# A change to a kernel

A Trainium2 kernel in raw Bass. Each change is traced through the code before it is run; then its result is given, and at the end why.

## The inputs

From the reference program:

~~~python
kernel_name = 'mk_adj_preln_d2_adj_r2_8a39d0'
~~~

The reference program's inputs, by name, type and shape:

~~~text
x: float32 [32, 256, 256]
adj: int32 [32, 256, 256]
L0_gnn_attn_w: float32 [3, 512]
L0_gnn_attn_b: float32 [3]
L0_gnn_W1: float32 [3, 256, 1024]
L0_gnn_b1: float32 [3, 1024]
L0_gnn_W2: float32 [3, 1024, 256]
L0_gnn_b2: float32 [3, 256]
L0_gnn_g1: float32 [3, 256]
L0_gnn_beta1: float32 [3, 256]
L0_gnn_g2: float32 [3, 256]
L0_gnn_beta2: float32 [3, 256]
L1_gnn_W: float32 [256, 256]
L1_gnn_a: float32 [512, 1]
~~~

## The kernel

This version passes the check below.

~~~python
import concourse.bass as bass
from concourse import mybir
from contextlib import ExitStack
def gnn_adjacency_kernel(nc, x, adj, vectors, attn_b, w1, b1, w2, w_out, a_out, neg_mask, out):
    F32 = mybir.dt.float32
    F32R = mybir.dt.float32r
    BF16 = mybir.dt.bfloat16
    I32 = mybir.dt.int32
    ALU = mybir.AluOpType
    ACT = mybir.ActivationFunctionType
    AX = mybir.AxisListType
    P = 128
    BATCH, N, D = x.shape
    LAYERS, HIDDEN = w1.shape[0], w1.shape[2]
    GRAPHS = 2
    GROUPS = BATCH // GRAPHS
    NB = N // P
    KB = D // P
    TILES = GRAPHS * NB
    FB = HIDDEN // P
    TOK = TILES * P
    UNITS = LAYERS * GROUPS
    EPS = 1e-5
    SLOPE = 0.2
    TOP = 16
    DMA = 16
    VEC = ("w_src", "w_dst", "gamma1", "beta1", "b2", "gamma2", "beta2")
    NV = len(VEC)
    x_rows = x.rearrange("b n d -> (b n) d")
    adj_rows = adj.rearrange("b n d -> (b n) d")
    out_rows = out.rearrange("b n d -> (b n) d")
    def dram_group(rows, g):
        return rows[bass.ds(g * TOK, TOK), :].rearrange("(c p) d -> p c d", p=P)
    ctx = ExitStack()
    with ctx:
        def sb(name, shape, dt):
            return ctx.enter_context(nc.sbuf_tensor(name, shape, dt))
        def sem(name):
            return ctx.enter_context(nc.semaphore(name))
        state = sb("state", [P, GROUPS, TILES, D], F32)
        w1_hi = sb("w1_hi", [P, KB, HIDDEN], F32R)
        w1_lo = sb("w1_lo", [P, KB, HIDDEN], F32R)
        w2_hi = sb("w2_hi", [P, FB, D], F32R)
        w2_lo = sb("w2_lo", [P, FB, D], F32R)
        w_raw = sb("w_raw", [P, 2, 1024], F32)
        vec = sb("vec", [P, LAYERS, NV, D], F32)
        mask = sb("mask", [P, 2, TILES, N], BF16)
        prob = sb("prob", [P, TILES, N], F32)
        x_hi = sb("x_hi", [P, TILES, D], F32R)
        x_lo = sb("x_lo", [P, TILES, D], F32R)
        pt_hi = sb("pt_hi", [P, GRAPHS, NB, N], F32R)
        pt_lo = sb("pt_lo", [P, GRAPHS, NB, N], F32R)
        h = sb("h", [P, TILES, D], F32)
        h_bias = sb("h_bias", [P, 2, TILES, D], F32)
        ht_hi = sb("ht_hi", [P, KB, TOK], F32R)
        ht_lo = sb("ht_lo", [P, KB, TOK], F32R)
        g_raw = sb("g_raw", [P, 2, TOK], F32)
        gt_hi = sb("gt_hi", [P, FB, TOK], F32R)
        gt_lo = sb("gt_lo", [P, FB, TOK], F32R)
        ident = sb("ident", [P, P], F32)
        ident_r = sb("ident_r", [P, P], F32R)
        neg_diag = sb("neg_diag", [P, P], BF16)
        b1_col = sb("b1_col", [P, LAYERS * FB], F32)
        ab_col = sb("ab_col", [P, LAYERS], F32)
        src_dst = sb("src_dst", [P, 2, TILES], F32)
        src_b = sb("src_b", [P, TILES], F32)
        dst_hi = sb("dst_hi", [P, TILES], F32R)
        dst_lo = sb("dst_lo", [P, TILES], F32R)
        neg_max = sb("neg_max", [P, TILES], F32)
        row_sum = sb("row_sum", [P, TILES], F32)
        row_inv = sb("row_inv", [P, TILES], F32)
        neg_inv = sb("neg_inv", [P, TILES], F32)
        stats = sb("stats", [P, TILES, 6], F32)
        mean_var = sb("mean_var", [P, TILES, 2], F32)
        var_eps = sb("var_eps", [P, TILES], F32)
        rstd = sb("rstd", [P, TILES], F32)
        minus_half = sb("minus_half", [P, TILES], F32)
        top8 = sb("top8", [P, TILES, 8], F32)
        next8 = sb("next8", [P, TILES, 8], F32)
        mask_dram = nc.dram_tensor("mask_store", [GROUPS, P, TILES * N], BF16, kind="Internal").ap()
        z_ps = ctx.enter_context(nc.psum_tensor("z_ps", [P, 2, TOK], F32))
        y_ps = ctx.enter_context(nc.psum_tensor("y_ps", [P, TILES, D], F32))
        s_ps = ctx.enter_context(nc.psum_tensor("s_ps", [P, TILES, D], F32))
        t_ps = ctx.enter_context(nc.psum_tensor("t_ps", [P, 2, TOK], F32))
        wh_hi = [gt_hi[:, 2 * i:2 * i + 2, :].rearrange("p f (c d) -> p (f c) d", d=D)
                 for i in range(2)]
        wh_lo = [gt_lo[:, 2 * i:2 * i + 2, :].rearrange("p f (c d) -> p (f c) d", d=D)
                 for i in range(2)]
        elu = [vec[:, 1 + i, 0:TILES, :] for i in range(2)]
        wh_unused = vec[:, 0, 2:2 + TILES, :].bitcast(BF16).rearrange("p c (s n) -> p c s n", s=2)
        agg_ps = z_ps[:, :, :].rearrange("p b (c d) -> p (b c) d", d=D)
        wo_hi, wo_lo = w1_hi[:, 0, :], w1_lo[:, 0, :]
        const_loaded = sem("const_loaded")
        const_set = sem("const_set")
        ident_set = sem("ident_set")
        x_loaded = [sem(f"x_loaded{i}") for i in range(2)]
        adj_loaded = [sem(f"adj_loaded{i}") for i in range(2)]
        adj_eye = sem("adj_eye")
        mask_made = sem("mask_made")
        mask_stored = sem("mask_stored")
        in_normed = sem("in_normed")
        x_ready = sem("x_ready")
        w_loaded = [sem(f"w_loaded{i}") for i in range(2)]
        w_hi_done = sem("w_hi_done")
        w_split = sem("w_split")
        mask_loaded = sem("mask_loaded")
        node_scores = sem("node_scores")
        src_done = sem("src_done")
        dst_hi_done = sem("dst_hi_done")
        dst_done = sem("dst_done")
        x_hi_done = sem("x_hi_done")
        x_split = sem("x_split")
        scores_done = sem("scores_done")
        edges_done = sem("edges_done")
        leaky_done = sem("leaky_done")
        max_done = sem("max_done")
        exp_done = sem("exp_done")
        inv_done = sem("inv_done")
        neg_inv_done = sem("neg_inv_done")
        pt_done = sem("pt_done")
        pt_hi_done = sem("pt_hi_done")
        pt_split = sem("pt_split")
        agg_done = sem("agg_done")
        res1_done = sem("res1_done")
        stats_done = sem("stats_done")
        aggr_done = sem("aggr_done")
        eps_done = sem("eps_done")
        rstd_done = sem("rstd_done")
        norm1_done = sem("norm1_done")
        gamma1_done = sem("gamma1_done")
        h_done = sem("h_done")
        h_bias_done = sem("h_bias_done")
        ht_done = sem("ht_done")
        ht_hi_done = sem("ht_hi_done")
        ht_split = sem("ht_split")
        z_done = sem("z_done")
        g_done = sem("g_done")
        g_hi_done = sem("g_hi_done")
        g_split = sem("g_split")
        y_done = sem("y_done")
        res2_done = sem("res2_done")
        norm2_done = sem("norm2_done")
        gamma2_done = sem("gamma2_done")
        xin_loaded = [sem(f"xin_loaded{i}") for i in range(2)]
        adj2_loaded = [sem(f"adj2_loaded{i}") for i in range(2)]
        wo_loaded = sem("wo_loaded")
        wo_hi_done = sem("wo_hi_done")
        wo_split = sem("wo_split")
        x1_done = sem("x1_done")
        norm3_done = sem("norm3_done")
        mask3_done = sem("mask3_done")
        wh_done = sem("wh_done")
        wh_hi_done = sem("wh_hi_done")
        top8_done = sem("top8_done")
        replaced = sem("replaced")
        next8_done = sem("next8_done")
        kept_done = sem("kept_done")
        neg_part = sem("neg_part")
        pos_part = sem("pos_part")
        elu_exp = sem("elu_exp")
        elu_done = sem("elu_done")
        out_ready = sem("out_ready")
        out_stored = [sem(f"out_stored{i}") for i in range(2)]
        block = ctx.enter_context(nc.Block())
        def final_steps(eng, step):
            step(0, 0)
            with eng.Fori(0, GROUPS // 2 - 1) as i:
                step(2 * i + 1, 1)
                step(2 * i + 2, 0)
            step(GROUPS - 1, 1)
        def wait_alone(eng, semaphore, count):
            eng.wait_ge(semaphore, count)
            eng.nop(nofuse=True)
        CHUNKS = 4
        NORMS_IN = GROUPS
        def norm1_index(u):
            return NORMS_IN + (0 if isinstance(u, int) and u == 0 else 2 * u - 1)
        def norm2_index(t):
            last = isinstance(t, int) and t == UNITS - 1
            return NORMS_IN + 2 * t + (1 if last else 2)
        def norm3_index(d):
            return NORMS_IN + 2 * UNITS + d
        def weight_chunk(hi, k):
            w1_part, w2_part = (w1_hi, w2_hi) if hi else (w1_lo, w2_lo)
            if k < 2:
                return w1_part[:, k, :]
            return w2_part[:, (k - 2) * 4:(k - 1) * 4, :].rearrange("p f d -> p (f d)")
        @block.sync
        def _(sp):
            sp.dma_start(ident[:, :], neg_mask[:, 0:P]).then_inc(const_loaded, DMA)
            sp.dma_start(g_raw[:, 0, 0:P], neg_mask[:, P:2 * P]).then_inc(const_loaded, DMA)
            sp.dma_start(b1_col[:, :], b1).then_inc(const_loaded, DMA)
            sp.dma_start(ab_col[:, :], attn_b.partition_broadcast(P)).then_inc(const_loaded, DMA)
            sp.dma_start(vec[:, :, :, :].rearrange("p l v d -> p (l v d)"),
                         vectors.partition_broadcast(P)).then_inc(const_loaded, DMA)
            def load_group(g, slot):
                sp.dma_start(state[:, bass.ds(g, 1), :, :].rearrange("p g c d -> p (g c) d"),
                             dram_group(x_rows, g)).then_inc(x_loaded[slot], DMA)
                sp.dma_start(h_bias[:, slot, :, :].bitcast(I32),
                             dram_group(adj_rows, g)).then_inc(adj_loaded[slot], DMA)
            def store_mask(g, slot):
                wait_alone(sp, mask_made, g + 1)
                sp.dma_start(mask_dram[bass.ds(g, 1), :, :].rearrange("g p n -> (g p) n"),
                             mask[:, slot, :, :].rearrange("p c n -> p (c n)")
                             ).then_inc(mask_stored, DMA)
                wait_alone(sp, mask_stored, DMA * (g + 1))
            load_group(0, 0)
            load_group(1, 1)
            with sp.Fori(0, GROUPS // 2 - 1) as i:
                for slot in range(2):
                    g = 2 * i + slot
                    store_mask(g, slot)
                    load_group(g + 2, slot)
            for slot in range(2):
                store_mask(GROUPS - 2 + slot, slot)
            def load_mask(u):
                slot = u % 2
                g = u % GROUPS
                if not (isinstance(u, int) and u == 0):
                    wait_alone(sp, mask_loaded, DMA * u)
                if not (isinstance(u, int) and u < 2):
                    wait_alone(sp, scores_done, u - 1)
                sp.dma_start(mask[:, bass.ds(slot, 1), :, :].rearrange("p s c n -> p (s c n)"),
                             mask_dram[bass.ds(g, 1), :, :].rearrange("g p n -> (g p) n")
                             ).then_inc(mask_loaded, DMA)
            def load_weights(l, k):
                if k < 2:
                    src = w1[bass.ds(l, 1), k * P:(k + 1) * P, :].rearrange("l p n -> (l p) n")
                    dst = w_raw[:, k % 2, :]
                else:
                    f0 = (k - 2) * 4
                    src = w2[bass.ds(l, 1), f0 * P:(f0 + 4) * P, :].rearrange(
                        "l (f p) d -> p (l f) d", p=P)
                    dst = w_raw[:, k % 2, :].rearrange("p (f d) -> p f d", f=4)
                if not (isinstance(l, int) and l == 0 and k < 2):
                    wait_alone(sp, w_split, CHUNKS * l + k - 1)
                sp.dma_start(dst, src).then_inc(w_loaded[k % 2], DMA)
            def layer_loads(l, units):
                load_weights(l, 2)
                load_weights(l, 3)
                with sp.Fori(0, units) as g:
                    load_mask(l * GROUPS + g + 3)
            load_mask(0)
            load_mask(1)
            load_weights(0, 0)
            load_weights(0, 1)
            load_mask(2)
            with sp.Fori(0, LAYERS - 1) as l:
                layer_loads(l, GROUPS)
                load_weights(l + 1, 0)
                load_weights(l + 1, 1)
            layer_loads(LAYERS - 1, GROUPS - 3)
            wait_alone(sp, g_split, FB * UNITS)
            sp.dma_start(g_raw[:, 0, :].rearrange("p (k d) -> p k d", k=KB),
                         w_out.rearrange("(k p) d -> p k d", p=P)).then_inc(wo_loaded, DMA)
            wait_alone(sp, x_ready, GROUPS + UNITS)
            sp.dma_start(vec[:, 0, 0:2, :].rearrange("p v d -> p (v d)"),
                         a_out.partition_broadcast(P)).then_inc(wo_loaded, DMA)
            def load_again(d, slot):
                if isinstance(d, int) and d < 2:
                    wait_alone(sp, w_split, CHUNKS * LAYERS)
                    wait_alone(sp, res2_done, 2 * UNITS)
                else:
                    wait_alone(sp, x1_done, d - 1)
                    wait_alone(sp, mask3_done, d - 1)
                sp.dma_start(w_raw[:, slot, :].rearrange("p (c d) -> p c d", c=TILES),
                             dram_group(x_rows, d)).then_inc(xin_loaded[slot], DMA)
                sp.dma_start(h_bias[:, slot, :, :].bitcast(I32),
                             dram_group(adj_rows, d)).then_inc(adj2_loaded[slot], DMA)
            def store_out(d, slot):
                wait_alone(sp, out_ready, d + 1)
                sp.dma_start(dram_group(out_rows, d),
                             state[:, bass.ds(d, 1), :, :].rearrange("p g c d -> p (g c) d")
                             ).then_inc(out_stored[slot], DMA)
            load_again(0, 0)
            load_again(1, 1)
            load_again(2, 0)
            with sp.Fori(0, GROUPS // 2 - 2) as i:
                for slot in range(2):
                    store_out(2 * i + slot, slot)
                    load_again(2 * i + slot + 3, 1 - slot)
            store_out(GROUPS - 4, 0)
            load_again(GROUPS - 1, 1)
            for d in range(GROUPS - 3, GROUPS):
                store_out(d, d % 2)
            for slot in range(2):
                sp.wait_ge(out_stored[slot], DMA * (GROUPS // 2))
        @block.gpsimd
        def _(pool):
            nc.gpsimd.memset(minus_half[:, :], -0.5).then_inc(const_set, 1)
            pool.wait_ge(const_set, 1)
            def root(n):
                wait_alone(pool, aggr_done, n + 1)
                nc.gpsimd.tensor_scalar(var_eps[:, :], mean_var[:, :, 1], EPS, None, ALU.add
                                        ).then_inc(eps_done, 1)
                wait_alone(pool, eps_done, n + 1)
                nc.gpsimd.tensor_tensor(rstd[:, :], var_eps[:, :], minus_half[:, :], ALU.pow
                                        ).then_inc(rstd_done, 1)
            def row(l, name, tiles=TILES):
                return vec[:, bass.ds(l, 1), VEC.index(name), :].to_broadcast([P, tiles, D])
            def unit_state(u):
                return state[:, bass.ds(u % GROUPS, 1), :, :].rearrange("p g c d -> p (g c) d")
            def attend(u):
                wait_alone(pool, x_ready, u + 1)
                if not (isinstance(u, int) and u == 0):
                    wait_alone(pool, agg_done, u)
                nc.gpsimd.tensor_copy(x_hi[:, :, :], unit_state(u)).then_inc(x_hi_done, 1)
            def gather_scale(l, u):
                root(norm1_index(u))
                wait_alone(pool, norm1_done, u + 1)
                nc.gpsimd.tensor_tensor(h[:, :, :], h[:, :, :], row(l, "gamma1"), ALU.mult
                                        ).then_inc(gamma1_done, 1)
                wait_alone(pool, gamma1_done, u + 1)
                nc.gpsimd.tensor_tensor(h[:, :, :], h[:, :, :], row(l, "beta1"), ALU.add
                                        ).then_inc(h_done, 1)
            def gather_bias(l, u):
                wait_alone(pool, h_done, u + 1)
                nc.gpsimd.tensor_tensor(
                    h_bias[:, bass.ds(u % 2, 1), :, :].rearrange("p s c d -> p (s c) d"),
                    h[:, :, :], row(l, "b2"), ALU.add).then_inc(h_bias_done, 1)
            def feed_scale(l, t):
                root(norm2_index(t))
                wait_alone(pool, norm2_done, t + 1)
                nc.gpsimd.tensor_tensor(unit_state(t), unit_state(t), row(l, "gamma2"), ALU.mult
                                        ).then_inc(gamma2_done, 1)
                wait_alone(pool, gamma2_done, t + 1)
                nc.gpsimd.tensor_tensor(unit_state(t), unit_state(t), row(l, "beta2"), ALU.add
                                        ).then_inc(x_ready, 1)
            def step(l, t, l_next=None, l_after=None):
                if l_next is not None:
                    gather_scale(l_next, t + 1)
                if l_after is not None:
                    attend(t + 2)
                if l_next is not None:
                    gather_bias(l_next, t + 1)
                feed_scale(l, t)
            with pool.Fori(0, GROUPS) as g:
                root(g)
            attend(0)
            gather_scale(0, 0)
            gather_bias(0, 0)
            attend(1)
            with pool.Fori(0, LAYERS - 1) as l:
                with pool.Fori(0, GROUPS) as g:
                    t = l * GROUPS + g
                    step(l, t, (t + 1) // GROUPS, (t + 2) // GROUPS)
            last, t0 = LAYERS - 1, (LAYERS - 1) * GROUPS
            with pool.Fori(0, GROUPS - 2) as g:
                step(last, t0 + g, last, last)
            step(last, UNITS - 2, last)
            step(last, UNITS - 1)
            def add_input(d, slot, k):
                wait_alone(pool, xin_loaded[slot], DMA * (k + 1))
                nc.gpsimd.tensor_tensor(unit_state(d), unit_state(d),
                                        w_raw[:, slot, :].rearrange("p (c d) -> p c d", c=TILES),
                                        ALU.add).then_inc(x1_done, 1)
            def final_mask(d, slot, k):
                wait_alone(pool, adj2_loaded[slot], DMA * (k + 1))
                wait_alone(pool, scores_done, UNITS + d - 1)
                nc.gpsimd.tensor_scalar(mask[:, slot, :, :], h_bias[:, slot, :, :].bitcast(I32),
                                        0.0, 1.0, ALU.is_gt, ALU.subtract).then_inc(mask3_done, 1)
            def add_result(d, slot):
                wait_alone(pool, elu_done, d + 1)
                nc.gpsimd.tensor_tensor(unit_state(d), unit_state(d), elu[slot], ALU.add
                                        ).then_inc(out_ready, 1)
            def final_step(k, p):
                last = isinstance(k, int) and k == GROUPS - 1
                if not last:
                    root(norm3_index(k + 1))
                    final_mask(k + 1, 1 - p, (k + 1) // 2)
                if not (isinstance(k, int) and k == 0):
                    add_result(k - 1, 1 - p)
                if not (isinstance(k, int) and k + 2 >= GROUPS):
                    add_input(k + 2, p, (k + 2) // 2)
            add_input(0, 0, 0)
            root(norm3_index(0))
            final_mask(0, 0, 0)
            add_input(1, 1, 0)
            final_step(0, 0)
            with pool.Fori(0, GROUPS // 2 - 2) as i:
                final_step(2 * i + 1, 1)
                final_step(2 * i + 2, 0)
            final_step(GROUPS - 3, 1)
            final_step(GROUPS - 2, 0)
            final_step(GROUPS - 1, 1)
            add_result(GROUPS - 1, 1)
        @block.scalar
        def _(act):
            def unit_state(u):
                return state[:, bass.ds(u % GROUPS, 1), :, :].rearrange("p g c d -> p (g c d)")
            with act.Fori(0, GROUPS) as g:
                act.wait_ge(in_normed, g + 1)
                nc.scalar.activation(unit_state(g), unit_state(g), ACT.Relu).then_inc(x_ready, 1)
            def edge_scores(u):
                act.wait_ge(scores_done, u + 1)
                act.wait_ge(src_done, u + 1)
                if not (isinstance(u, int) and u == 0):
                    act.wait_ge(pt_done, u)
                for c in range(TILES):
                    ins = nc.scalar.activation(prob[:, c, :], s_ps[:, c, :], ACT.Identity,
                                               bias=src_b[:, c:c + 1])
                ins.then_inc(edges_done, 1)
            def exps(u):
                act.wait_ge(max_done, u + 1)
                for c in range(TILES):
                    ins = nc.scalar.activation(prob[:, c, :], prob[:, c, :], ACT.Exp,
                                               bias=neg_max[:, c:c + 1],
                                               accum_out=row_sum[:, c:c + 1])
                ins.then_inc(exp_done, 1)
            def transposed_hi(u):
                if not (isinstance(u, int) and u == 0):
                    act.wait_ge(agg_done, u)
                act.wait_ge(pt_done, u + 1)
                for b in range(GRAPHS):
                    nc.scalar.activation(pt_hi[:, b, :, :].rearrange("p j i -> p (j i)"),
                                         t_ps[:, b, :], ACT.Copy).then_inc(pt_hi_done, 1)
            def h_hi(v, func=ACT.Copy, base=0):
                if not base:
                    if not (isinstance(v, int) and v == 0):
                        act.wait_ge(z_done, FB * v)
                act.wait_ge(ht_done, v + base + 1)
                for k in range(KB):
                    nc.scalar.activation(ht_hi[:, k, :], t_ps[:, k, :], func).then_inc(ht_hi_done, 1)
            def gelu(l, t, f):
                act.wait_ge(z_done, FB * t + f + 1)
                if f >= 2:
                    act.wait_ge(g_split, FB * t + f - 1)
                nc.scalar.activation(g_raw[:, f % 2, :], z_ps[:, f % 2, :], ACT.Gelu,
                                     bias=b1_col[:, bass.ds(l * FB + f, 1)]).then_inc(g_done, 1)
                act.wait_ge(g_done, FB * t + f + 1)
                nc.scalar.activation(gt_hi[:, f, :], g_raw[:, f % 2, :], ACT.Copy
                                     ).then_inc(g_hi_done, 1)
            def split_weights(l):
                for k in range(CHUNKS):
                    act.wait_ge(w_loaded[k % 2], DMA * (2 * l + k // 2 + 1))
                    nc.scalar.activation(weight_chunk(True, k), w_raw[:, k % 2, :], ACT.Copy
                                         ).then_inc(w_hi_done, 1)
            def step(l, t, gathers=True, attends=True):
                for f in range(FB):
                    if f == 2 and gathers:
                        transposed_hi(t + 1)
                    gelu(l, t, f)
                if attends:
                    edge_scores(t + 2)
                    exps(t + 2)
                if gathers:
                    h_hi(t + 1)
            edge_scores(0)
            exps(0)
            transposed_hi(0)
            h_hi(0)
            edge_scores(1)
            exps(1)
            with act.Fori(0, LAYERS - 1) as l:
                split_weights(l)
                with act.Fori(0, GROUPS) as g:
                    step(l, l * GROUPS + g)
            last, t0 = LAYERS - 1, (LAYERS - 1) * GROUPS
            split_weights(last)
            with act.Fori(0, GROUPS - 2) as g:
                step(last, t0 + g)
            step(last, UNITS - 2, attends=False)
            step(last, UNITS - 1, gathers=False, attends=False)
            act.wait_ge(wo_loaded, 2 * DMA)
            nc.scalar.activation(wo_hi[:, 0:KB * D], g_raw[:, 0, :], ACT.Copy
                                 ).then_inc(wo_hi_done, 1)
            def project_hi(d, p):
                for b in range(2):
                    act.wait_ge(wh_done, 2 * d + b + 1)
                    nc.scalar.activation(wh_hi[p][:, 2 * b:2 * b + 2, :],
                                         y_ps[:, 2 * b:2 * b + 2, :], ACT.Copy
                                         ).then_inc(wh_hi_done, 1)
            def elu_parts(d, p):
                act.wait_ge(agg_done, UNITS + d + 1)
                act.wait_ge(neg_inv_done, d + 1)
                if not (isinstance(d, int) and d < 2):
                    act.wait_ge(out_ready, d - 1)
                for c in range(TILES):
                    nc.scalar.activation(elu[p][:, c, :], agg_ps[:, c, :], ACT.Relu,
                                         scale=neg_inv[:, c:c + 1]).then_inc(neg_part, 1)
                for c in range(TILES):
                    ins = nc.scalar.activation(agg_ps[:, c, :], agg_ps[:, c, :], ACT.Relu,
                                               scale=row_inv[:, c:c + 1])
                ins.then_inc(pos_part, 1)
                act.wait_ge(neg_part, TILES * (d + 1))
                nc.scalar.activation(elu[p], elu[p], ACT.Exp, scale=-1.0).then_inc(elu_exp, 1)
            def final_step(k, p):
                exps(UNITS + k)
                if not (isinstance(k, int) and k == GROUPS - 1):
                    h_hi(k + 1, ACT.Relu, UNITS)
                    project_hi(k + 1, 1 - p)
                transposed_hi(UNITS + k)
                if not (isinstance(k, int) and k == GROUPS - 1):
                    edge_scores(UNITS + k + 1)
                elu_parts(k, p)
            h_hi(0, ACT.Relu, UNITS)
            project_hi(0, 0)
            edge_scores(UNITS)
            final_steps(act, final_step)
        @block.tensor
        def _(pe):
            def split_product(out_ap, pairs, first=True, last=True):
                for n, (l_hi, l_lo, r_hi, r_lo) in enumerate(pairs):
                    nc.tensor.matmul(out_ap, l_hi, r_hi, start=(first and n == 0), stop=False)
                    nc.tensor.matmul(out_ap, l_hi, r_lo, start=False, stop=False)
                    ins = nc.tensor.matmul(out_ap, l_lo, r_hi, start=False,
                                           stop=(last and n == len(pairs) - 1))
                return ins
            def scores(u, slot=None):
                if slot is None:
                    pe.wait_ge(mask_loaded, DMA * (u + 1))
                    slot = u % 2
                pe.wait_ge(dst_done, u + 1)
                for c in range(TILES):
                    first = c // NB * NB
                    nc.tensor.matmul(s_ps[:, c, :], neg_diag[:, :],
                                     mask[:, bass.ds(slot, 1), c, :].rearrange("p s n -> p (s n)"),
                                     start=True, stop=False)
                    for j in range(NB):
                        cols = s_ps[:, c, j * P:(j + 1) * P]
                        for part in (dst_hi, dst_lo):
                            ins = nc.tensor.matmul(
                                cols, part[:, first + j:first + j + 1].to_broadcast([P, P]),
                                ident_r[:, :], start=False,
                                stop=(part is dst_lo and j == NB - 1))
                ins.then_inc(scores_done, 1)
            def transpose_prob(u, ready):
                pe.wait_ge(ready[0], ready[1])
                for b in range(GRAPHS):
                    for j in range(NB):
                        for i in range(NB):
                            at = j * N + i * P
                            ins = nc.tensor.transpose(t_ps[:, b, at:at + P],
                                                      prob[:, b * NB + i, j * P:(j + 1) * P],
                                                      ident[:, :])
                ins.then_inc(pt_done, 1)
            def aggregate(u, to=s_ps, feat_hi=x_hi, feat_lo=x_lo):
                pe.wait_ge(pt_split, GRAPHS * (u + 1))
                pe.wait_ge(x_split, u + 1)
                for b in range(GRAPHS):
                    for i in range(NB):
                        at = slice(i * P, (i + 1) * P)
                        ins = split_product(to[:, b * NB + i, :],
                                            [(pt_hi[:, b, j, at], pt_lo[:, b, j, at],
                                              feat_hi[:, b * NB + j, :], feat_lo[:, b * NB + j, :])
                                             for j in range(NB)])
                ins.then_inc(agg_done, 1)
            def transpose_h(ready):
                pe.wait_ge(ready[0], ready[1])
                for k in range(KB):
                    for c in range(TILES):
                        ins = nc.tensor.transpose(t_ps[:, k, c * P:(c + 1) * P],
                                                  h[:, c, k * P:(k + 1) * P], ident[:, :])
                ins.then_inc(ht_done, 1)
            def expand(t, f):
                if f == 0:
                    pe.wait_ge(ht_split, KB * (t + 1))
                if f >= 2:
                    pe.wait_ge(g_done, FB * t + f - 1)
                at = slice(f * P, (f + 1) * P)
                split_product(z_ps[:, f % 2, :],
                              [(w1_hi[:, k, at], w1_lo[:, k, at], ht_hi[:, k, :], ht_lo[:, k, :])
                               for k in range(KB)]).then_inc(z_done, 1)
            def contract(t, c):
                at = slice(c * P, (c + 1) * P)
                for f in range(FB):
                    if c == 0:
                        pe.wait_ge(g_split, FB * t + f + 1)
                    pairs = [(gt_hi[:, f, at], gt_lo[:, f, at], w2_hi[:, f, :], w2_lo[:, f, :])]
                    ins = split_product(y_ps[:, c, :], pairs, f == 0, f == FB - 1)
                if c % 2:
                    ins.then_inc(y_done, 1)
            def step(t, gathers=True, attends=True):
                for f in range(FB):
                    if f == 2 and gathers:
                        transpose_prob(t + 1, (exp_done, t + 2))
                    if f == 4 and gathers:
                        aggregate(t + 1)
                    expand(t, f)
                if attends:
                    pe.wait_ge(res1_done, t + 2)
                    scores(t + 2)
                contract(t, 0)
                contract(t, 1)
                contract(t, 2)
                if gathers:
                    transpose_h((h_done, t + 2))
                contract(t, 3)
            pe.wait_ge(ident_set, 3)
            scores(0)
            transpose_prob(0, (exp_done, 1))
            aggregate(0)
            pe.wait_ge(pt_split, GRAPHS)
            transpose_h((h_done, 1))
            pe.wait_ge(res1_done, 1)
            scores(1)
            with pe.Fori(0, LAYERS - 1) as l:
                wait_alone(pe, w_split, CHUNKS * (l + 1))
                with pe.Fori(0, GROUPS) as g:
                    step(l * GROUPS + g)
            t0 = (LAYERS - 1) * GROUPS
            pe.wait_ge(w_split, CHUNKS * LAYERS)
            with pe.Fori(0, GROUPS - 2) as g:
                step(t0 + g)
            step(UNITS - 2, attends=False)
            step(UNITS - 1, gathers=False, attends=False)
            def project(d):
                pe.wait_ge(ht_split, KB * (UNITS + d + 1))
                if not (isinstance(d, int) and d == 0):
                    pe.wait_ge(dst_done, UNITS + d)
                    pe.wait_ge(x_split, UNITS + d)
                for c in range(TILES):
                    at = slice(c * P, (c + 1) * P)
                    ins = split_product(y_ps[:, c, :],
                                        [(ht_hi[:, k, at], ht_lo[:, k, at],
                                          wo_hi[:, k * D:(k + 1) * D],
                                          wo_lo[:, k * D:(k + 1) * D]) for k in range(KB)])
                    if c % 2:
                        ins.then_inc(wh_done, 1)
            def final_scores(d, p):
                pe.wait_ge(mask3_done, d + 1)
                scores(UNITS + d, p)
            def final_step(k, p):
                more = not (isinstance(k, int) and k == GROUPS - 1)
                if more:
                    pe.wait_ge(pt_split, GRAPHS * (UNITS + k))
                    transpose_h((norm3_done, k + 2))
                    project(k + 1)
                    pe.wait_ge(ht_split, KB * (UNITS + k + 2))
                transpose_prob(UNITS + k, (kept_done, k + 1))
                if more:
                    final_scores(k + 1, 1 - p)
                aggregate(UNITS + k, agg_ps, wh_hi[p], wh_lo[p])
            pe.wait_ge(wo_split, 1)
            transpose_h((norm3_done, 1))
            project(0)
            final_scores(0, 0)
            final_steps(pe, final_step)
        @block.vector
        def _(dve):
            def unit_state(u):
                return state[:, bass.ds(u % GROUPS, 1), :, :].rearrange("p g c d -> p (g c) d")
            def tile_state(u, c):
                return state[:, bass.ds(u % GROUPS, 1), c, :].rearrange("p g d -> p (g d)")
            def moments(n, rows):
                for c in range(TILES):
                    ins = nc.vector.bn_stats(stats[:, c, :], rows(c))
                ins.then_inc(stats_done, 1)
                wait_alone(dve, stats_done, n + 1)
                for c in range(TILES):
                    ins = nc.vector.bn_aggr(mean_var[:, c, :], stats[:, c, :])
                ins.then_inc(aggr_done, 1)
            def normalise(n, rows, to, done):
                dve.wait_ge(rstd_done, n + 1)
                for c in range(TILES):
                    ins = nc.vector.tensor_scalar(to(c), rows(c), mean_var[:, c, 0:1],
                                                  rstd[:, c:c + 1], ALU.subtract, ALU.mult)
                ins.then_inc(done, 1)
            dve.wait_ge(const_loaded, 5 * DMA)
            nc.vector.tensor_copy(ident_r[:, :], ident[:, :]).then_inc(ident_set, 1)
            nc.vector.tensor_copy(neg_diag[:, :], g_raw[:, 0, 0:P]).then_inc(ident_set, 2)
            def enter(g, slot, k):
                dve.wait_ge(adj_loaded[slot], DMA * (k + 1))
                edges = h_bias[:, slot, :, :].bitcast(I32)
                for i in range(NB):
                    own = edges[:, i:TILES:NB, i * P:(i + 1) * P]
                    ins = nc.vector.tensor_tensor(own, own, ident[:, :].unsqueeze(1).to_broadcast(
                        [P, GRAPHS, P]), ALU.add)
                ins.then_inc(adj_eye, 1)
                wait_alone(dve, x_loaded[slot], DMA * (k + 1))
                for c in range(TILES):
                    ins = nc.vector.bn_stats(stats[:, c, :], tile_state(g, c))
                ins.then_inc(stats_done, 1)
                wait_alone(dve, stats_done, g + 1)
                for c in range(TILES):
                    ins = nc.vector.bn_aggr(mean_var[:, c, :], stats[:, c, :])
                ins.then_inc(aggr_done, 1)
                dve.wait_ge(adj_eye, g + 1)
                nc.vector.tensor_scalar(mask[:, slot, :, :], edges, 0.0, 1.0, ALU.is_gt,
                                        ALU.subtract).then_inc(mask_made, 1)
                normalise(g, lambda c: tile_state(g, c), lambda c: tile_state(g, c), in_normed)
            with dve.Fori(0, GROUPS // 2) as k:
                for slot in range(2):
                    enter(2 * k + slot, slot, k)
            prob_unused = prob[:, :, :].bitcast(BF16).rearrange("p c (s n) -> p c s n", s=2)
            def node_products(rows, s, w, unused=prob_unused):
                for c in range(TILES):
                    ins = nc.vector.scalar_tensor_tensor(
                        unused[:, c, s, :], rows(c), 1.0, w, ALU.mult, ALU.mult,
                        accum_out=src_dst[:, s, c:c + 1])
                return ins
            def node_scores_end(u, ins, bias):
                ins.then_inc(node_scores, 1)
                dve.wait_ge(node_scores, u + 1)
                nc.vector.tensor_copy(dst_hi[:, :], src_dst[:, 1, :]).then_inc(dst_hi_done, 1)
                if bias is None:
                    nc.vector.tensor_copy(src_b[:, :], src_dst[:, 0, :]).then_inc(src_done, 1)
                else:
                    nc.vector.tensor_scalar(src_b[:, :], src_dst[:, 0, :], bias, None, ALU.add
                                            ).then_inc(src_done, 1)
                dve.wait_ge(dst_hi_done, u + 1)
                nc.vector.tensor_tensor(dst_lo[:, :], src_dst[:, 1, :], dst_hi[:, :].bitcast(F32),
                                        ALU.subtract).then_inc(dst_done, 1)
            def layer_row(l, name):
                return vec[:, bass.ds(l, 1), VEC.index(name), :].rearrange("p l d -> p (l d)")
            def source_scores(l, u):
                dve.wait_ge(x_ready, u + 1)
                if not (isinstance(u, int) and u == 0):
                    dve.wait_ge(pt_done, u)
                node_products(lambda c: tile_state(u, c), 0, layer_row(l, "w_src"))
            def target_scores(l, u):
                ins = node_products(lambda c: tile_state(u, c), 1, layer_row(l, "w_dst"))
                node_scores_end(u, ins, ab_col[:, bass.ds(l, 1)])
            def x_low(u):
                dve.wait_ge(x_hi_done, u + 1)
                nc.vector.tensor_tensor(x_lo[:, :, :], unit_state(u), x_hi[:, :, :].bitcast(F32),
                                        ALU.subtract).then_inc(x_split, 1)
            def row_max(u):
                dve.wait_ge(edges_done, u + 1)
                nc.vector.scalar_tensor_tensor(prob[:, :, :], prob[:, :, :], SLOPE, prob[:, :, :],
                                               ALU.mult, ALU.max).then_inc(leaky_done, 1)
                dve.wait_ge(leaky_done, u + 1)
                nc.vector.tensor_reduce(neg_max[:, :], prob[:, :, :], AX.X, ALU.max, negate=True
                                        ).then_inc(max_done, 1)
            def transposed_low(u):
                for b in range(GRAPHS):
                    dve.wait_ge(pt_hi_done, GRAPHS * u + b + 1)
                    nc.vector.tensor_tensor(
                        pt_lo[:, b, :, :].rearrange("p j i -> p (j i)"), t_ps[:, b, :],
                        pt_hi[:, b, :, :].rearrange("p j i -> p (j i)").bitcast(F32),
                        ALU.subtract).then_inc(pt_split, 1)
            def invert(u):
                dve.wait_ge(exp_done, u + 1)
                nc.vector.reciprocal(row_inv[:, :], row_sum[:, :]).then_inc(inv_done, 1)
            def residual1(u):
                dve.wait_ge(agg_done, u + 1)
                dve.wait_ge(inv_done, u + 1)
                if not (isinstance(u, int) and u == 0):
                    dve.wait_ge(h_bias_done, u)
                    dve.wait_ge(ht_done, u)
                for c in range(TILES):
                    ins = nc.vector.scalar_tensor_tensor(h[:, c, :], s_ps[:, c, :],
                                                         row_inv[:, c:c + 1], tile_state(u, c),
                                                         ALU.mult, ALU.add)
                ins.then_inc(res1_done, 1)
            def norm1_moments(u):
                wait_alone(dve, res1_done, u + 1)
                moments(norm1_index(u), lambda c: h[:, c, :])
            def norm1(u):
                normalise(norm1_index(u), lambda c: h[:, c, :], lambda c: h[:, c, :], norm1_done)
            def h_low(v):
                for k in range(KB):
                    dve.wait_ge(ht_hi_done, KB * v + k + 1)
                    nc.vector.tensor_tensor(ht_lo[:, k, :], t_ps[:, k, :],
                                            ht_hi[:, k, :].bitcast(F32), ALU.subtract
                                            ).then_inc(ht_split, 1)
            def feed_low(t, f):
                dve.wait_ge(g_hi_done, FB * t + f + 1)
                nc.vector.tensor_tensor(gt_lo[:, f, :], g_raw[:, f % 2, :],
                                        gt_hi[:, f, :].bitcast(F32), ALU.subtract
                                        ).then_inc(g_split, 1)
            def residual2(t, b):
                dve.wait_ge(y_done, 2 * t + b + 1)
                dve.wait_ge(h_bias_done, t + 1)
                rows = state[:, bass.ds(t % GROUPS, 1), 2 * b:2 * b + 2, :].rearrange(
                    "p g c d -> p (g c) d")
                hb = h_bias[:, bass.ds(t % 2, 1), 2 * b:2 * b + 2, :].rearrange(
                    "p s c d -> p (s c) d")
                nc.vector.tensor_tensor(rows, y_ps[:, 2 * b:2 * b + 2, :], hb, ALU.add
                                        ).then_inc(res2_done, 1)
            def norm2_moments(t):
                wait_alone(dve, res2_done, 2 * (t + 1))
                moments(norm2_index(t), lambda c: tile_state(t, c))
            def norm2(t):
                normalise(norm2_index(t), lambda c: tile_state(t, c), lambda c: tile_state(t, c),
                          norm2_done)
            def split_weights(l):
                for k in range(CHUNKS):
                    dve.wait_ge(w_hi_done, CHUNKS * l + k + 1)
                    nc.vector.tensor_tensor(weight_chunk(False, k), w_raw[:, k % 2, :],
                                            weight_chunk(True, k).bitcast(F32), ALU.subtract
                                            ).then_inc(w_split, 1)
            def step(t, gathers=True, l_after=None):
                for f in range(FB):
                    if gathers:
                        if f == 2:
                            transposed_low(t + 1)
                            invert(t + 1)
                        if f == 5:
                            residual1(t + 1)
                        if f == 6:
                            norm1_moments(t + 1)
                    if l_after is not None:
                        if f == 3:
                            source_scores(l_after, t + 2)
                        if f == 4:
                            target_scores(l_after, t + 2)
                    feed_low(t, f)
                if gathers:
                    norm1(t + 1)
                if l_after is not None:
                    row_max(t + 2)
                residual2(t, 0)
                if gathers:
                    h_low(t + 1)
                residual2(t, 1)
                norm2_moments(t)
                if l_after is not None:
                    x_low(t + 2)
                norm2(t)
            def attend(u):
                source_scores(0, u)
                target_scores(0, u)
                row_max(u)
                x_low(u)
            attend(0)
            transposed_low(0)
            invert(0)
            residual1(0)
            norm1_moments(0)
            norm1(0)
            h_low(0)
            attend(1)
            with dve.Fori(0, LAYERS - 1) as l:
                split_weights(l)
                with dve.Fori(0, GROUPS) as g:
                    t = l * GROUPS + g
                    step(t, l_after=(t + 2) // GROUPS)
            last, t0 = LAYERS - 1, (LAYERS - 1) * GROUPS
            split_weights(last)
            with dve.Fori(0, GROUPS - 2) as g:
                step(t0 + g, l_after=last)
            step(UNITS - 2)
            step(UNITS - 1, gathers=False)
            dve.wait_ge(wo_hi_done, 1)
            nc.vector.tensor_tensor(wo_lo[:, 0:KB * D], g_raw[:, 0, :],
                                    wo_hi[:, 0:KB * D].bitcast(F32), ALU.subtract
                                    ).then_inc(wo_split, 1)
            def norm3_moments(d):
                wait_alone(dve, x1_done, d + 1)
                moments(norm3_index(d), lambda c: tile_state(d, c))
            def norm3(d):
                dve.wait_ge(ht_done, UNITS + d)
                normalise(norm3_index(d), lambda c: tile_state(d, c), lambda c: h[:, c, :],
                          norm3_done)
            def relu_low(d):
                for k in range(KB):
                    dve.wait_ge(ht_hi_done, KB * (UNITS + d) + k + 1)
                    nc.vector.scalar_tensor_tensor(ht_lo[:, k, :], t_ps[:, k, :], 0.0,
                                                   ht_hi[:, k, :].bitcast(F32), ALU.max,
                                                   ALU.subtract).then_inc(ht_split, 1)
            def project_low(d, p):
                for b in range(2):
                    dve.wait_ge(wh_hi_done, 2 * d + b + 1)
                    ins = nc.vector.tensor_tensor(
                        wh_lo[p][:, 2 * b:2 * b + 2, :], y_ps[:, 2 * b:2 * b + 2, :],
                        wh_hi[p][:, 2 * b:2 * b + 2, :].bitcast(F32), ALU.subtract)
                ins.then_inc(x_split, 1)
            def top_eight(d):
                for c in range(TILES):
                    ins = nc.vector.max(top8[:, c, :], prob[:, c, :])
                ins.then_inc(top8_done, 1)
                wait_alone(dve, top8_done, d + 1)
                for c in range(TILES):
                    ins = nc.vector.match_replace(rest[:, c, :], top8[:, c, :], prob[:, c, :], -1.0)
                ins.then_inc(replaced, 1)
            def keep_top(d):
                wait_alone(dve, replaced, d + 1)
                for c in range(TILES):
                    ins = nc.vector.max(next8[:, c, :], rest[:, c, :])
                ins.then_inc(next8_done, 1)
                dve.wait_ge(next8_done, d + 1)
                kth = TOP - 8 - 1
                for c in range(TILES):
                    ins = nc.vector.scalar_tensor_tensor(prob[:, c, :], prob[:, c, :],
                                                         next8[:, c, kth:kth + 1], prob[:, c, :],
                                                         ALU.is_ge, ALU.mult)
                ins.then_inc(kept_done, 1)
            def join_parts(d, p):
                dve.wait_ge(pos_part, d + 1)
                dve.wait_ge(elu_exp, d + 1)
                for b in range(2):
                    at = slice(2 * b, 2 * b + 2)
                    ins = nc.vector.scalar_tensor_tensor(elu[p][:, at, :], elu[p][:, at, :], -1.0,
                                                         agg_ps[:, at, :], ALU.add, ALU.add)
                ins.then_inc(elu_done, 1)
            def project_scores(d):
                dve.wait_ge(wh_done, 2 * d + 2)
                node_products(lambda c: y_ps[:, c, :], 0, vec[:, 0, 0, :], wh_unused)
                ins = node_products(lambda c: y_ps[:, c, :], 1, vec[:, 0, 1, :], wh_unused)
                node_scores_end(UNITS + d, ins, None)
            rest = g_raw[:, :, :].rearrange("p s (c n) -> p (s c) n", n=N)
            dve.wait_ge(wo_loaded, 2 * DMA)
            norm3_moments(0)
            norm3(0)
            relu_low(0)
            project_low(0, 0)
            project_scores(0)
            def final_step(k, p):
                u = UNITS + k
                more = not (isinstance(k, int) and k == GROUPS - 1)
                if more:
                    norm3_moments(k + 1)
                row_max(u)
                if not (isinstance(k, int) and k == 0):
                    join_parts(k - 1, 1 - p)
                if more:
                    norm3(k + 1)
                invert(u)
                dve.wait_ge(inv_done, u + 1)
                nc.vector.tensor_scalar(neg_inv[:, :], row_inv[:, :], -1.0, None, ALU.mult
                                        ).then_inc(neg_inv_done, 1)
                top_eight(k)
                if more:
                    relu_low(k + 1)
                keep_top(k)
                if more:
                    project_low(k + 1, 1 - p)
                    project_scores(k + 1)
                transposed_low(u)
            final_steps(dve, final_step)
            join_parts(GROUPS - 1, 1)
def kernel(**inputs):
    import numpy as np
    import concourse.bacc as bacc
    from concourse import mybir as mb
    from concourse.bass_utils import run_bass_kernel_spmd
    get = {k: np.ascontiguousarray(v) for k, v in inputs.items()}
    layers, d2 = get["L0_gnn_attn_w"].shape
    d = d2 // 2
    w = get["L0_gnn_attn_w"]
    vectors = np.stack([w[:, :d], w[:, d:], get["L0_gnn_g1"], get["L0_gnn_beta1"], get["L0_gnn_b2"],
                        get["L0_gnn_g2"], get["L0_gnn_beta2"]], axis=1).reshape(-1)
    b1 = get["L0_gnn_b1"]
    b1_cols = b1.reshape(layers, -1, 128).transpose(2, 0, 1).reshape(128, -1)
    eye = np.eye(128, dtype=np.float32)
    arrays = {
        "x": get["x"], "adj": get["adj"], "vectors": vectors, "attn_b": get["L0_gnn_attn_b"],
        "w1": get["L0_gnn_W1"], "b1": b1_cols, "w2": get["L0_gnn_W2"], "w_out": get["L1_gnn_W"],
        "a_out": get["L1_gnn_a"].reshape(-1),
        "diagonals": np.concatenate([eye, eye * np.float32(9e15)], axis=1),
    }
    nc = bacc.Bacc("TRN2", target_bir_lowering=False, num_devices=1)
    arrays = {f"in_{k}": np.ascontiguousarray(v) for k, v in arrays.items()}
    args = [nc.dram_tensor(k, a.shape, mb.dt.from_np(a.dtype), kind="ExternalInput").ap()
            for k, a in arrays.items()]
    out = nc.dram_tensor("out_x", get["x"].shape, mb.dt.float32, kind="ExternalOutput").ap()
    gnn_adjacency_kernel(nc, *args, out)
    r = run_bass_kernel_spmd(nc, [arrays], core_ids=[0])
    return r.results[0]["out_x"]
~~~

## The check

Each version is built for the chip and then run in the instruction-level simulator with its race detector on. The run must end, and the outputs must be finite and agree with the reference within bounds. A version can fail by a data race, a semaphore race, a deadlock, NaN or inf, wrong values, a read of memory that it has not written, or a refusal by the build. The simulator fills memory that was never written with NaN and refuses most reads of bytes that still belong to an earlier tile. The race detector takes semaphore waits and drains, with what follows from them, as order. Queue order serves between TensorE's matmuls and transposes, except in the row-tile case below; on another engine it does not order a compute instruction's write after an earlier compute instruction's read, whatever the distance. It also counts as data races, when nothing orders them, two engines on one PSUM bank and 32-partition quadrant, reads included; two matmuls from different row tiles of one tiling mode into one bank and quadrant; and two Pool instructions in which different Q7 cores both read or both write the same 16 partitions, the cores being counted from each operand's start partition. A wait on an engine's compute instruction covers its earlier compute instructions. Most reads of SBUF or PSUM bytes last written under another tensor's name are refused, padding included.

## Change 1, to the kernel above

~~~diff
--- before.py
+++ after.py
@@ -473,8 +473,6 @@
             def elu_parts(d, p):
                 act.wait_ge(agg_done, UNITS + d + 1)
                 act.wait_ge(neg_inv_done, d + 1)
-                if not (isinstance(d, int) and d < 2):
-                    act.wait_ge(out_ready, d - 1)
                 for c in range(TILES):
                     nc.scalar.activation(elu[p][:, c, :], agg_ps[:, c, :], ACT.Relu,
                                          scale=neg_inv[:, c:c + 1]).then_inc(neg_part, 1)
@@ -485,18 +483,22 @@
                 act.wait_ge(neg_part, TILES * (d + 1))
                 nc.scalar.activation(elu[p], elu[p], ACT.Exp, scale=-1.0).then_inc(elu_exp, 1)
             def final_step(k, p):
+                more = not (isinstance(k, int) and k == GROUPS - 1)
                 exps(UNITS + k)
-                if not (isinstance(k, int) and k == GROUPS - 1):
+                if more:
                     h_hi(k + 1, ACT.Relu, UNITS)
+                if not (isinstance(k, int) and k == 0):
+                    elu_parts(k - 1, 1 - p)
+                if more:
                     project_hi(k + 1, 1 - p)
                 transposed_hi(UNITS + k)
-                if not (isinstance(k, int) and k == GROUPS - 1):
+                if more:
                     edge_scores(UNITS + k + 1)
-                elu_parts(k, p)
             h_hi(0, ACT.Relu, UNITS)
             project_hi(0, 0)
             edge_scores(UNITS)
             final_steps(act, final_step)
+            elu_parts(GROUPS - 1, 1)
         @block.tensor
         def _(pe):
             def split_product(out_ap, pairs, first=True, last=True):
@@ -857,6 +859,7 @@
                         wh_hi[p][:, 2 * b:2 * b + 2, :].bitcast(F32), ALU.subtract)
                 ins.then_inc(x_split, 1)
             def top_eight(d):
+                wait_alone(dve, exp_done, UNITS + d + 1)
                 for c in range(TILES):
                     ins = nc.vector.max(top8[:, c, :], prob[:, c, :])
                 ins.then_inc(top8_done, 1)
@@ -902,17 +905,17 @@
                 if more:
                     norm3_moments(k + 1)
                 row_max(u)
+                if more:
+                    norm3(k + 1)
+                top_eight(k)
+                if more:
+                    relu_low(k + 1)
                 if not (isinstance(k, int) and k == 0):
                     join_parts(k - 1, 1 - p)
-                if more:
-                    norm3(k + 1)
                 invert(u)
                 dve.wait_ge(inv_done, u + 1)
                 nc.vector.tensor_scalar(neg_inv[:, :], row_inv[:, :], -1.0, None, ALU.mult
                                         ).then_inc(neg_inv_done, 1)
-                top_eight(k)
-                if more:
-                    relu_low(k + 1)
                 keep_top(k)
                 if more:
                     project_low(k + 1, 1 - p)
~~~

### Trace

1. Hunks, in order.
 - ACT `elu_parts`: the wait `act.wait_ge(out_ready, d - 1)` for d >= 2 goes. It touches `elu[p]` (rows of `vec`), written by ACT and read by Pool `add_result`.
 - ACT `final_step`: `elu_parts(k, p)` leaves the end of step k. `elu_parts(k - 1, 1 - p)` now runs in step k, after `exps` and `h_hi(k + 1)` and before `project_hi(k + 1)`. It touches `agg_ps` (the `z_ps` banks), `row_inv`, `neg_inv`, `elu`.
 - ACT tail: `elu_parts(GROUPS - 1, 1)` after the last step.
 - DVE `top_eight`: gains `wait_alone(dve, exp_done, UNITS + d + 1)`.
 - DVE `final_step`: the order becomes `row_max`, `norm3(k+1)`, `top_eight(k)`, `relu_low(k+1)`, `join_parts(k-1)`, `invert`, `neg_inv`, `keep_top`, and so on.

2. Can the new order deadlock? Take a middle step k.
 - ACT `exps(k)` needs `max_done`. That comes from DVE `row_max`, which needs `edges_done` from ACT step k-1.
 - ACT `h_hi(k+1)` needs PE `transpose_h(k+1)`, which needs `norm3_done` k+2 from DVE. In DVE, `norm3(k+1)` now comes before any wait on ACT's elu work. It needs Pool `root(norm3_index(k + 1))`.
 - Pool reaches that root after step k-1, whose `add_result(k-2)` waits for `elu_done` k-1, given by `join_parts(k-2)` in DVE step k-1. That is earlier.
 - DVE `join_parts(k-1)` needs `pos_part` k from ACT `elu_parts(k-1)`. That needs `agg_done` of UNITS+k (PE step k-1) and `neg_inv_done` k (DVE step k-1). Both are earlier.
 - PE `project(k+1)` needs `relu_low(k+1)`, which needs `h_hi(k+1)`; both come before the join. `transpose_prob(k)` needs `keep_top(k)`, which follows the join. `transposed_hi(k)` follows.
 
 No cycle appears.

3. The ends. At k=0 the elu and join calls are skipped. At k=G-1 (G for `GROUPS`) ACT runs `exps`, `elu_parts(G-2)`, `transposed_hi(G-1)`, `elu_parts(G-1)`. DVE runs `row_max`, `top_eight`, `join_parts(G-2)`, `invert`, `keep_top`, `transposed_low`, `join_parts(G-1)`. Every d is done once and the counts of `neg_part`, `pos_part` and `elu_exp` stay in order of d. No hang here.

4. Is `row_inv` or `neg_inv` overwritten while the late `elu_parts(k-1)` still reads it? The writers are `invert(k)` and the `neg_inv` tensor_scalar on DVE. Before them `join_parts(k-1)` waits for `pos_part` k and `elu_exp` k, whose instructions follow all reads of both columns on ACT. A wait on an engine's compute instruction covers its earlier compute instructions, so this closes.

5. Is `agg_ps` overwritten early? PE `aggregate(UNITS + k)` waits for `pt_split` of step k, incremented by `transposed_low(u)` after `join_parts(k-1)` in DVE order. The join waited for ACT's `pos_part` and `elu_exp`. So ACT and DVE are finished with those banks. ACT and DVE themselves meet on them only after `pos_part`. Closed, and with it the bank conflict.

6. Does `top_eight` read `prob` too soon now that `invert` no longer precedes it? The new `wait_alone(dve, exp_done, UNITS + d + 1)` replaces the wait that `invert` gave. Its write to `rest` follows reads in `keep_top(k-1)`, and those were covered by `dve.wait_ge(next8_done, d + 1)`. `row_sum` is written by `exps(k)` after `max_done` of k, which follows `invert(k-1)`. Closed.

7. Now the removed wait. Pool reads `elu[slot]` in `add_result(d - 2, slot)`, incrementing `out_ready` to d-1. ACT writes the same slot in `elu_parts(d)`. Does another chain order them? Pool's step k is, in order: `root(norm3_index(k + 1))`, `final_mask(k + 1)`, `add_result(k - 1)`, `add_input(k + 2)`. So `add_result(d-2)` is in Pool step d-1.

8. Middle trip. ACT runs `elu_parts(d)` in step d+1, after `h_hi(d+2)`. That waits for `ht_done` of d+2, which follows `norm3(d+2)`, which waits for `rstd_done` of Pool's `root` in step d+1. That root is after `add_result(d-2)` in step d-1, so it covers the read. For d=2: the read is `add_result(0)` in Pool step 1, and the root of norm3 index 4 is in Pool step 3. Ordered.

9. d = G-2. ACT step G-1 has no `h_hi`. But step G-2 ran `h_hi(G-1)`, which covers Pool's root in step G-2. The read to clear is `add_result(G-4)`, in Pool step G-3. Ordered.

10. Last, d = G-1, slot 1. The read to clear is `add_result(G-3, 1)`, in Pool step G-2, after `root(norm3_index(G-1))` and `final_mask(G-1)`. The latest Pool increments that any compute engine waits on:
 - `rstd_done` of norm3 index G-1: before that read.
 - `mask3_done` G, used by `final_scores(G-1)`: before that read.
 - `x1_done` G, from `add_input(G-1)` in Pool step G-3: before that read.
 
 In Pool step G-2 `add_input` is skipped, since `k + 2 >= GROUPS`. Step G-1 has only `add_result(G-2)`. Those later instructions increment `out_ready` alone.

11. Who waits on `out_ready` now? Only SP's `wait_alone(sp, out_ready, d + 1)` in `store_out`. SP's last load, `load_again(GROUPS - 1, 1)`, follows `store_out(GROUPS - 4, 0)`, which waits for `add_result(G-4)`, not for G-3. After that SP only stores and waits for `out_stored`; no order returns to ACT.

12. What `elu_parts(G-1)` does wait for: `agg_done` UNITS+G (PE) and `neg_inv_done` G (DVE). PE `aggregate(G-1)` rests on `pt_split` and `x_split`. DVE's last step waits on ACT, on itself and, through them, on PE; no new Pool increment enters. DVE's `elu_done` G-2 lets Pool start the read but does not show that it ended. Thus
 `nc.scalar.activation(elu[p][:, c, :], agg_ps[:, c, :], ACT.Relu, ...)`
 with d=G-1 has no order after Pool's `nc.gpsimd.tensor_tensor(unit_state(d), unit_state(d), elu[slot], ALU.add)` for G-3. `elu[1]` is `vec[:, 2, 0:TILES, :]` in both, the same bytes. The Trainium skill's overview says the engines are independent processors and that unsynchronised access to the same memory is a hazard.

13. Could the timing hide it? In time the Pool add would likely end well before, so values would stay right. The detector asks for semaphore order, and none exists on any schedule.

14. Operands: no instruction changes shape or engine, so build rules are not touched. No new read of unwritten bytes arises, since each `elu_parts(d)` still precedes `join_parts(d)` and `add_result(d)`.

15. Weighing: no deadlock, bank conflict or stale read was found elsewhere. Dropping the `out_ready` wait is covered for every group through `h_hi` and Pool's `root`, except the last, where Pool has no later root. The forecast is a write-after-read race on `elu[1]` between ACT's final `elu_parts(GROUPS - 1, 1)` and Pool's `add_result(GROUPS - 3, 1)`.

Verdict before the run: it fails with a data race (chance of passing: 6 in 100).

### Result

The version failed with a data race.

~~~text
RaceCondition: Single-core race (core 0)
WRITE(vec) without proper synchronization with prior op READ(vec) which is Pool instruction #611, but this WRITE is only synchronized with Pool instructions through #610.
Prior Instruction I-829 :  PL TensorTensor out=[dt.float32@state_set+13312:[[16384, 128], [1, 1024]]] in=[dt.float32@state_set+13312:[[16384, 128], [1, 1024]], dt.float32@vec_set+3584:[[5376, 128], [1, 1024]]] op=AluOpType.add  update:S[out_ready]++1
Current Instruction I-1408 : ACT Activation wait:S[neg_inv_done]>=16 out=[dt.float32@vec_set+3584:[[5376, 128], [1, 256]]] in=[dt.float32@z_ps_set:[[1024, 128], [1, 256]], 0, dt.float32@neg_inv_set:[[4, 128], [1, 1]], 0] func=ActivationFunctionType.Relu  update:S[neg_part]++1
~~~

## Trying a fix

Steps 10 to 12 found this fault. Pool #611 reads `vec_set+3584`, which is `elu[1]`, in `add_result(13, 1)`; ACT I-1408, waiting for `neg_inv_done` 16, is `elu_parts(15, 1)`, covered only through #610. The tail call must first wait for `out_ready` 14, thus `GROUPS - 2`.

~~~diff
--- before.py
+++ after.py
@@ -499,4 +499,5 @@
             edge_scores(UNITS)
             final_steps(act, final_step)
+            act.wait_ge(out_ready, GROUPS - 2)
             elu_parts(GROUPS - 1, 1)
         @block.tensor
~~~

The fourteenth increment of `out_ready` belongs to `add_result(13, 1)`, so the write now follows that read. It needs `join_parts(13)` in DVE step 14, which rests on no final ACT work, so no cycle arises. Pool's later increments follow the counted ones on one queue. Earlier groups keep the order through `h_hi`. The remaining risk is a second race in the last joins or stores that this one hid, which seems small. Chance of passing: 93 in 100.

The patched version passed the check.

The run confirms that one added wait clears the race and ends without a deadlock; it was not run on a chip. The patch cures the fault: the count asked for is exactly the one that `add_result(13, 1)` raises. It gives up the overlap of that add with the last `elu_parts` and keeps the change's new order. The same wait could stand in `elu_parts`, guarded for `GROUPS - 1`.

## Why change 1 failed

To the race detector, a write comes after an earlier read on another engine only by semaphore waits and drains, with what follows from them; how far apart the two run does not count. Before the change `act.wait_ge(out_ready, d - 1)` in `elu_parts` gave that order directly for each group from 2 on. After it, no Pool increment that the last `elu_parts` rests on comes after the read in `add_result(GROUPS - 3, 1)`. The Trainium skill's architecture page calls unsynchronised concurrent access a real hazard, so the missing order matters on a chip too, but whether the two would overlap there was not tested.

The trace in hindsight. The forecast was right, and steps 10 to 12 decided it: they listed Pool's last awaited increments, found `out_ready` awaited by SP alone, and named the racing pair. Step 13's "would likely end well before" is a guess about timing that no run shown settles. The patched version, with one added wait, passed, so the new `exp_done` wait, the late reads of `row_inv` and `neg_inv`, and the uses of `agg_ps` in steps 4 to 6 give no fault in the simulator.

To carry over. When a buffer-reuse wait is dropped because other waits imply it, check that they do so on every trip, the first and the last included: at an end, no instruction whose increment carries the order may follow the read.
